# A change to a kernel

A Trainium2 kernel in Tile for eight cores. Each change is traced through the code before it is run; then its result is given, and at the end why.

## The inputs

From the reference program:

~~~python
kernel_name = 'mk_decoder_preln_d1_seqx_r4_f71488'
~~~

The reference program's inputs, by name, type and shape, before any split over the cores:

~~~text
x: bfloat16 [32, 256, 256]
ctx_1024: bfloat16 [32, 120, 256]
mask_1x1xSxS2_fk1: bfloat16 [1, 1, 256, 120]
L0_attn_Wq: bfloat16 [256, 256]
L0_attn_bq: bfloat16 [256]
L0_attn_Wk: bfloat16 [256, 256]
L0_attn_bk: bfloat16 [256]
L0_attn_Wv: bfloat16 [256, 256]
L0_attn_bv: bfloat16 [256]
L0_attn_Wo: bfloat16 [256, 256]
L0_attn_bo: bfloat16 [256]
L0_xattn_Wq: bfloat16 [256, 256]
L0_xattn_bq: bfloat16 [256]
L0_xattn_Wk: bfloat16 [256, 256]
L0_xattn_bk: bfloat16 [256]
L0_xattn_Wv: bfloat16 [256, 256]
L0_xattn_bv: bfloat16 [256]
L0_xattn_Wo: bfloat16 [256, 256]
L0_xattn_bo: bfloat16 [256]
L0_ffn_w_gate: bfloat16 [768, 256]
L0_ffn_w_up: bfloat16 [768, 256]
L0_ffn_w_down: bfloat16 [256, 768]
~~~

## The kernel

This version passes the check below. Lines that stand in the diff are not repeated here, as marked.

~~~python
# ... lines 1 to 3 stand in the diff
F32 = mybir.dt.float32
I16 = mybir.dt.int16
U16 = mybir.dt.uint16
ALU = mybir.AluOpType
ACTF = mybir.ActivationFunctionType
AX = mybir.AxisListType
CORES = ("core_a", "core_b", "hbm")
QMAX = 32767.0
def input_shard_spec():
    return {
        "x": (CORES, None, None),
        "ctx_1024": (CORES, None, None),
        "L0_ffn_w_gate": (CORES, None),
        "L0_ffn_w_up": (CORES, None),
        "L0_ffn_w_down": (CORES, None),
    }
def band_mask():
    m = np.zeros((128, 256), np.float32)
    for j in range(4):
        for o in range(64):
            own = 64 * (j % 2)
            prev = 64 * ((j + 1) % 2)
            for k in range(64):
                if k <= o:
                    m[own + k, 64 * j + o] = 1.0
# ... lines 29 to 105 stand in the diff
    gai_ap = yflat[:, 0:6144].bitcast(I16).rearrange("p (u n) -> p u n", u=6)
    g2_ap = yflat[:, 6144:12288].rearrange("p (u n) -> p u n", u=6)
    x3T = yflat[:, 12288:14336].rearrange("p (k n) -> p k n", k=2)
# ... lines 109 to 341 stand in the diff
        for q, pap in enumerate(parts):
            nc.vector.tensor_reduce(col[:, q:q + 1], pap, axis=AX.X, op=ALU.max)
# ... lines 344 to 351 stand in the diff
        pb = pg.tile([128, 16], F32, name="pgb")
        nc.tensor.matmul(pb[:], lhsT=onesrow[:], rhs=recv[i][:].rearrange("p r f -> p (r f)"), start=True, stop=True)
        g = T([128, n], F32, f"gmax{i}")
        nc.vector.tensor_reduce(g[:], pb[:].rearrange("p (r f) -> p f r", f=2)[:, 0:n, :], axis=AX.X, op=ALU.max)
        return g
    def scalar_chain(g, prior, nm):
        s = T([128, 1], F32, "s" + nm)
        inv = T([128, 1], F32, "i" + nm)
        if prior is None:
            nc.vector.tensor_scalar(s[:], g, 1.0 / QMAX, 1e-12, ALU.mult, ALU.max)
            nc.vector.reciprocal(inv[:], s[:])
            return s, inv
        fl = T([128, 1], F32, "f" + nm)
        nc.vector.reciprocal(fl[:], prior)
        nc.vector.tensor_scalar(fl[:], fl[:], 1e-12, None, ALU.mult)
        nc.vector.tensor_scalar(s[:], g, 1.0 / QMAX, fl[:], ALU.mult, ALU.max)
        nc.vector.reciprocal(inv[:], s[:])
        real = T([128, 1], F32, "r" + nm)
        nc.vector.tensor_tensor(real[:], s[:], prior, ALU.mult)
        return real, inv
    g0 = gmax(0, [pmax[:]])
    s_x, inv_x = scalar_chain(g0[:, 0:1], None, "x")
    xi = xi_ap
    xq = T([128, 2, 1024], BF, "xq")
    for th in range(2):
        sl = slice(th * 512, th * 512 + 512)
        nc.vector.tensor_scalar(xi[:, :, sl], x3T[:, :, sl], inv_x[:], None, ALU.mult)
        nc.vector.tensor_copy(xq[:, :, sl], xi[:, :, sl])
    up = T([128, 6, 1024], BF, "up")
# ... lines 381 to 388 stand in the diff
                wap = W2[:, wi * 12 + k * 6 + u, :, :].rearrange("p r i -> p (r i)")
                for th in range(2):
# ... lines 391 to 426 stand in the diff
        sl = slice(th * 256, th * 256 + 256)
        nc.vector.tensor_scalar(upi[:, :, sl], oo[:, :, sl], inv_o[:], None, ALU.mult)
        nc.vector.tensor_copy(oq[:, :, sl], upi[:, :, sl])
    for b in range(NB):
        pm = pf.tile([128, 2, 512], F32, name="ff")
        for t in range(2):
            for u in range(6):
# ... lines 434 to 440 stand in the diff
        eng = nc.sync if r % 2 else nc.scalar
        eng.dma_start(out=out[r * 4:(r + 1) * 4].rearrange("b (t p) d -> p b t d", p=128),
                      in_=yall[:, r, :].rearrange("p (b t d) -> p b t d", b=4, t=2))
    es.close()
~~~

## The check

Each version is built for the chip and then run in the instruction-level simulator with its race detector on. The run must end, and the outputs must be finite and agree with the reference within bounds. A version can fail by a data race, a semaphore race, a deadlock, NaN or inf, wrong values, a read of memory that it has not written, or a refusal by the build. The simulator fills memory that was never written with NaN and refuses most reads of bytes that still belong to an earlier tile. Tile gives a tile its slot at its first write; tiles of one tag take their slots in the order in which the code first writes them, while other ready work may be reordered; a deadlock over slots is found when the kernel is built.

## Change 1, to the kernel above

~~~diff
--- before.py
+++ after.py
@@ -1,3 +1,5 @@
+from contextlib import ExitStack
+import ml_dtypes
 import numpy as np
 from concourse import mybir, bass
 BF = mybir.dt.bfloat16
@@ -29,77 +31,91 @@
                 elif j > 0:
                     m[prev + k, 64 * j + o] = 1.0
     return m
+class Slots:
+    def __init__(self, tiles):
+        self.free = list(tiles)
+    def get(self):
+        while not self.free:
+            yield
+        return self.free.pop(0)
+    def put(self, t):
+        self.free.append(t)
+def drain(gen):
+    for _ in gen:
+        pass
 def kernel(tc, ins, outs):
     nc = tc.nc
     out = outs[0]
     NB, S, D, S2, H = 4, 256, 256, 120, 16
-    tab = np.zeros((128, 128 + 256), np.float32)
+    p = np.arange(128)
+    tab = np.zeros((128, 384), np.float32)
     tab[:, 0:128] = np.eye(128)
-    tab[:, 128:384] = band_mask()
-    table = nc.inline_tensor(tab, name="consts_tab")
-    p = np.arange(128)
-    tab2 = np.zeros((128, 128 + 2), np.float32)
+    tab[:, 128:384] = 1.0 - band_mask()
+    table = nc.inline_tensor(tab.astype(ml_dtypes.bfloat16), name="consts_tab")
+    tab2 = np.zeros((128, 130), np.float32)
     tab2[:, 0:128] = np.eye(128)
-    tab2[:, 128] = (p % 32 < 16)
-    tab2[:, 129] = (p % 32 >= 16)
+    tab2[:, 128] = p % 32 < 16
+    tab2[:, 129] = p % 32 >= 16
     table2 = nc.inline_tensor(tab2, name="consts_tab2")
-    from contextlib import ExitStack
     es = ExitStack()
     pool = es.enter_context(tc.sbuf_pool(name="persist", bufs=1))
     def T(shape, dt, name):
         return pool.tile(shape, dt, name=name)
-    xs = []
-    for b in range(NB):
-        t = T([128, 2, D], BF, f"x{b}")
-        nc.sync.dma_start(out=t[:], in_=ins["x"][b].rearrange("(t p) d -> p t d", p=128))
-        xs.append(t)
+    xall = T([128, NB, 2, D], BF, "xall")
+    nc.sync.dma_start(out=xall[:, 0], in_=ins["x"][0].rearrange("(t p) d -> p t d", p=128))
     cst = T([128, 384], BF, "cst")
-    nc.gpsimd.dma_start(cst[:], table[:])
+    nc.scalar.dma_start(cst[:], table[:])
     cst2 = T([128, 130], F32, "cst2")
-    nc.scalar.dma_start(cst2[:], table2[:])
-    ident = cst[:, 0:128]
-    band = cst[:, 128:384]
-    ident32 = cst2[:, 0:128]
-    even = cst2[:, 128:129]
-    odd = cst2[:, 129:130]
+    nc.gpsimd.dma_start(cst2[:], table2[:])
+    ident, band = cst[:, 0:128], cst[:, 128:384]
+    ident32, even, odd = cst2[:, 0:128], cst2[:, 128:129], cst2[:, 129:130]
     W = {}
-    for i, n in enumerate(["L0_attn_Wq", "L0_attn_Wk", "L0_attn_Wv", "L0_attn_Wo",
-                           "L0_xattn_Wq", "L0_xattn_Wk", "L0_xattn_Wv", "L0_xattn_Wo"]):
-        t = T([128, 2, D], BF, "w" + n)
-        eng = nc.scalar if i % 2 else nc.sync
-        eng.dma_start(out=t[:], in_=ins[n][:, :].rearrange("(k p) d -> p k d", p=128))
-        W[n] = t
-    bias_names = ["L0_attn_bq", "L0_attn_bk", "L0_attn_bv", "L0_xattn_bq", "L0_xattn_bk", "L0_xattn_bv"]
-    braw = T([128, 6, 2], BF, "braw")
-    for i, n in enumerate(bias_names):
-        nc.gpsimd.dma_start(braw[:, i, :], ins[n][:].rearrange("(k p) -> p k", p=128))
-    bias = T([128, 6, 2], F32, "bias")
-    nc.vector.tensor_copy(bias[:], braw[:])
-    bo = {}
-    for n in ["L0_attn_bo", "L0_xattn_bo"]:
-        t = T([128, D], BF, "bb" + n)
-        nc.gpsimd.dma_start(t[:], ins[n][:].partition_broadcast(128))
-        bo[n] = t
-    ctxs = []
-    for b in range(NB):
-        t = T([S2, D], BF, f"ctx{b}")
-        nc.scalar.dma_start(out=t[:], in_=ins["ctx_1024"][b])
-        ctxs.append(t)
+    def load_w(eng, n):
+        W[n] = T([128, 2, D], BF, "w" + n)
+        eng.dma_start(out=W[n][:], in_=ins[n][:, :].rearrange("(k p) d -> p k d", p=128))
+    braw = T([128, 4, 2], BF, "braw")
+    def load_b(eng, i, n):
+        eng.dma_start(braw[:, i, :], ins[n][:].rearrange("(k p) -> p k", p=128))
+    borow = T([1, 2, D], BF, "borow")
+    load_w(nc.scalar, "L0_attn_Wq")
+    load_w(nc.sync, "L0_attn_Wk")
+    load_b(nc.scalar, 0, "L0_attn_bq")
+    load_w(nc.sync, "L0_attn_Wv")
+    nc.sync.dma_start(out=xall[:, 1:4], in_=ins["x"][1:4].rearrange("b (t p) d -> p b t d", p=128))
+    load_b(nc.scalar, 1, "L0_attn_bv")
+    load_w(nc.sync, "L0_attn_Wo")
+    nc.scalar.dma_start(borow[:, 0, :], ins["L0_attn_bo"][:].unsqueeze(0))
+    ctxs = T([S2, NB, D], BF, "ctxs")
+    nc.sync.dma_start(out=ctxs[:], in_=ins["ctx_1024"][:].rearrange("b s d -> s b d"))
+    load_w(nc.scalar, "L0_xattn_Wk")
+    load_w(nc.sync, "L0_xattn_Wv")
     mk = T([128, 2, S2], BF, "mk")
     nc.sync.dma_start(mk[:], ins["mask_1x1xSxS2_fk1"][0, 0].rearrange("(t p) k -> p t k", p=128))
+    load_w(nc.sync, "L0_xattn_Wq")
+    load_b(nc.gpsimd, 2, "L0_xattn_bq")
+    load_b(nc.gpsimd, 3, "L0_xattn_bv")
+    nc.gpsimd.dma_start(borow[:, 1, :], ins["L0_xattn_bo"][:].unsqueeze(0))
+    load_w(nc.sync, "L0_xattn_Wo")
     wgu = T([96, 2, D], BF, "wgu")
-    nc.scalar.dma_start(wgu[:, 0, :], ins["L0_ffn_w_gate"][:, :])
-    nc.scalar.dma_start(wgu[:, 1, :], ins["L0_ffn_w_up"][:, :])
+    nc.sync.dma_start(wgu[:, 0, :], ins["L0_ffn_w_gate"][:, :])
+    nc.sync.dma_start(wgu[:, 1, :], ins["L0_ffn_w_up"][:, :])
     wdn = T([32, 768], BF, "wdn")
-    nc.scalar.dma_start(wdn[:], ins["L0_ffn_w_down"][:, :])
-    mh = T([128, 1], F32, "mhalf")
+    nc.sync.dma_start(wdn[:], ins["L0_ffn_w_down"][:, :])
+    mh = T([128, 2], F32, "mhalf")
     nc.gpsimd.memset(mh[:], -0.5)
     onesrow = T([1, 128], F32, "onesrow")
     nc.gpsimd.memset(onesrow[:], 1.0)
+    onesb = T([1, 128], BF, "onesb")
+    nc.gpsimd.memset(onesb[:], 1.0)
+    onescol = T([128, 1], F32, "onescol")
+    nc.gpsimd.memset(onescol[:], 1.0)
+    bias = T([128, 4, 2], F32, "bias")
     wsh = T([128, 576], BF, "wsh")
     WG = T([128, 8, 576], BF, "WG")
     recv = [T([1, 8, 2], F32, f"recv{i}") for i in range(4)]
     snd = [T([1, 2], F32, f"snd{i}") for i in range(4)]
+    for i in (0, 2, 3):
+        nc.gpsimd.memset(snd[i][:], 0.0)
     yT = T([128, 2048], BF, "ysend")
     yall = T([128, 8, 2048], BF, "yall")
     yflat = yall[:].rearrange("p r f -> p (r f)")
@@ -109,233 +125,386 @@
     xi_ap = yflat[:, 14336:16384].bitcast(I16).rearrange("p (k n) -> p k n", k=2)
     cc = es.enter_context(tc.collective(replica_groups=[list(range(8))],
                                         shared_outs=[WG[:], *[r[:] for r in recv], yall[:]], sems=6))
+    x2a = T([128, NB, 2, D], BF, "x2a")
+    rall = T([128, 2, NB, 2, 2, 8], F32, "rall")
+    pmax = T([128, NB], F32, "pmax")
     ps = ExitStack()
-    psc = ps.enter_context(tc.psum_pool(name="psc", bufs=2))
-    pmm = ps.enter_context(tc.psum_pool(name="pmm", bufs=2))
-    pav = ps.enter_context(tc.psum_pool(name="pav", bufs=2))
-    work = es.enter_context(tc.sbuf_pool(name="work", bufs=2))
-    def mmt(shape, dt):
-        return pmm.tile(shape, dt, name="mm")
+    ap = ps.enter_context(tc.sbuf_pool(name="attn", bufs=1))
+    pp = ps.enter_context(tc.psum_pool(name="pp", bufs=1))
+    SC = Slots([pp.tile([128, 2, 512], F32, name=f"sc{i}") for i in range(2)])
+    MM = Slots([pp.tile([128, 512], F32, name=f"mm{i}") for i in range(2)])
+    AV = Slots([pp.tile([128, 512], F32, name=f"av{i}") for i in range(2)])
+    PT = Slots([ap.tile([128, 2, 2, 256], BF, name=f"P{i}") for i in range(6)])
     def lpbq(src, P, n, outap, nm):
         nb = n // 32
         s3 = src.rearrange("p (b k) -> p b k", k=32)
-        amax = T([P, nb], F32, nm + "am")
+        amax = ap.tile([P, nb], F32, name=nm + "am")
         nc.vector.tensor_reduce(amax[:], s3, axis=AX.X, op=ALU.max, apply_absolute_value=True)
-        sc = T([P, nb], F32, nm + "sc")
+        sc = ap.tile([P, nb], F32, name=nm + "sc")
         nc.vector.tensor_scalar(sc[:], amax[:], 1.0 / 7.0, 1e-12, ALU.mult, ALU.max)
-        inv = T([P, nb], F32, nm + "inv")
+        inv = ap.tile([P, nb], F32, name=nm + "inv")
         nc.vector.reciprocal(inv[:], sc[:])
-        q = T([P, n], F32, nm + "q")
+        yield
+        q = ap.tile([P, n], F32, name=nm + "q")
         nc.gpsimd.tensor_tensor(q[:].rearrange("p (b k) -> p b k", k=32), s3,
                                 inv[:].unsqueeze(2).to_broadcast([P, nb, 32]), ALU.mult)
-        qi = T([P, n], I16, nm + "qi")
-        nc.gpsimd.tensor_scalar(qi[:], q[:], 7.0, -8.0, ALU.min, ALU.max)
-        nc.vector.tensor_tensor(outap.rearrange("p (b k) -> p b k", k=32), qi[:].rearrange("p (b k) -> p b k", k=32),
+        qi = ap.tile([P, n], I16, name=nm + "qi")
+        yield
+        nc.vector.tensor_scalar(qi[:], q[:], 7.0, -8.0, ALU.min, ALU.max)
+        yield
+        nc.gpsimd.tensor_tensor(outap.rearrange("p (b k) -> p b k", k=32), qi[:].rearrange("p (b k) -> p b k", k=32),
                                 sc[:].unsqueeze(2).to_broadcast([P, nb, 32]), ALU.mult)
-    wguq = T([96, 512], BF, "wguq")
-    wdnq = T([32, 768], BF, "wdnq")
-    lpbq(wgu[:].rearrange("p a d -> p (a d)"), 96, 512, wguq[:], "gu")
-    lpbq(wdn[:], 32, 768, wdnq[:], "dn")
-    pt = mmt([128, 1024], BF)
-    for a in range(4):
-        nc.tensor.transpose(pt[:, a * 96:(a + 1) * 96], wguq[:, a * 128:(a + 1) * 128], ident[0:96, 0:96])
-    nc.vector.tensor_copy(wsh[:, 0:384], pt[:, 0:384])
-    pt = mmt([128, 1024], BF)
-    wd4 = wdnq[:].rearrange("p (r u i) -> p u r i", r=8, u=6)
-    wdp = T([32, 6, 128], BF, "wdp")
-    nc.gpsimd.tensor_copy(wdp[:].rearrange("p u (r i) -> p u r i", r=8), wd4)
-    for u in range(6):
-        nc.tensor.transpose(pt[:, u * 32:(u + 1) * 32], wdp[:, u, :], ident[0:32, 0:32])
-    nc.vector.tensor_copy(wsh[:, 384:576], pt[:, 0:192])
-    winc = cc.remote_dma_broadcast_einops(WG[:], wsh[:], remote_sem=cc.sems[0], repeat="R p f -> S p R f")
-    negI = T([S2, S2], BF, "negI")
-    nc.scalar.mul(negI[:], ident[0:S2, 0:S2], -4.0e9)
-    maskT = T([S2, S], BF, "maskT")
-    pt = mmt([128, 1024], BF)
-    for t in range(2):
-        nc.tensor.transpose(pt[0:S2, t * 128:(t + 1) * 128], mk[:, t, :], ident)
-    nc.vector.tensor_copy(maskT[:], pt[0:S2, 0:256])
-    ctxT = T([128, 2, NB * S2], BF, "ctxT")
-    for b in range(NB):
-        pt = mmt([128, 1024], BF)
-        for k in range(2):
-            nc.tensor.transpose(pt[:, k * 120:(k + 1) * 120], ctxs[b][:, k * 128:(k + 1) * 128], ident[0:S2, 0:S2])
-        nc.vector.tensor_copy(ctxT[:, :, b * S2:(b + 1) * S2], pt[:, 0:240].rearrange("p (k s) -> p k s", k=2))
-    def evac_k(dst_e, dst_o, src, bk):
-        nc.vector.tensor_scalar(dst_e, src, bk, even, ALU.add, ALU.mult)
-        nc.vector.tensor_scalar(dst_o, src, bk, odd, ALU.add, ALU.mult)
-    KX = T([128, 2, 2, NB * S2], BF, "KX")
-    for c in range(2):
-        pm = mmt([128, 512], F32)
-        for k in range(2):
-            nc.tensor.matmul(pm[:, 0:480], lhsT=W["L0_xattn_Wk"][:, k, c * 128:(c + 1) * 128], rhs=ctxT[:, k, :],
-                             start=(k == 0), stop=(k == 1))
-        evac_k(KX[:, c, 0, :], KX[:, c, 1, :], pm[:, 0:480], bias[:, 4, c:c + 1])
-    VX = []
-    for b in range(NB):
-        v = T([S2, H, 17], BF, f"VX{b}")
-        pm = mmt([128, 512], F32)
-        for k in range(2):
-            nc.tensor.matmul(pm[0:S2, 0:256], lhsT=ctxT[:, k, b * S2:(b + 1) * S2], rhs=W["L0_xattn_Wv"][:, k, :],
-                             start=(k == 0), stop=(k == 1))
-        nc.gpsimd.memset(v[:, :, 16:17], 1.0)
-        nc.scalar.copy(v[:, :, 0:16], pm[0:S2, 0:256].rearrange("p (h d) -> p h d", h=H))
-        VX.append(v)
-    def ln_stats(src_tiles, nm):
-        mv = work.tile([128, 2, 2], F32, name="mv" + nm)
-        st = work.tile([128, 2, 6], F32, name="st" + nm)
+        yield
+    state = {}
+    negI = ap.tile([128, 128], BF, name="negI")
+    nc.vector.tensor_scalar(negI[:], ident, -4.0e9, None, ALU.mult)
+    def ffn_weights():
+        wguq = ap.tile([96, 512], BF, name="wguq")
+        wdnq = ap.tile([32, 768], BF, name="wdnq")
+        yield from lpbq(wgu[:].rearrange("p a d -> p (a d)"), 96, 512, wguq[:], "gu")
+        yield from lpbq(wdn[:], 32, 768, wdnq[:], "dn")
+        m = yield from MM.get()
+        pt = m[:].bitcast(BF)
+        for a in range(4):
+            nc.tensor.transpose(pt[:, a * 96:(a + 1) * 96], wguq[:, a * 128:(a + 1) * 128], ident[0:96, 0:96])
+        nc.vector.tensor_copy(wsh[:, 0:384], pt[:, 0:384])
+        MM.put(m)
+        yield
+        wdp = ap.tile([32, 6, 128], BF, name="wdp")
+        nc.gpsimd.tensor_copy(wdp[:].rearrange("p u (r i) -> p u r i", r=8),
+                              wdnq[:].rearrange("p (r u i) -> p u r i", r=8, u=6))
+        m = yield from MM.get()
+        pt = m[:].bitcast(BF)
+        for u in range(6):
+            nc.tensor.transpose(pt[:, u * 32:(u + 1) * 32], wdp[:, u, :], ident[0:32, 0:32])
+        nc.vector.tensor_copy(wsh[:, 384:576], pt[:, 0:192])
+        MM.put(m)
+        state["winc"] = cc.remote_dma_broadcast_einops(WG[:], wsh[:], remote_sem=cc.sems[0], repeat="R p f -> S p R f")
+    maskT = ap.tile([S2, S], BF, name="maskT")
+    KX = ap.tile([128, 2, 2, NB * S2], BF, name="KX")
+    VX = ap.tile([S2, NB, H, 17], BF, name="VX")
+    bos = ap.tile([1, 2, D], BF, name="bos")
+    bosb = ap.tile([128, 2, D], BF, name="bosb")
+    def bias_rows():
+        nc.vector.tensor_copy(bias[:], braw[:])
+        for i, wo in enumerate(("L0_attn_Wo", "L0_xattn_Wo")):
+            m = yield from MM.get()
+            for k in range(2):
+                nc.tensor.matmul(m[0:1, 0:256], lhsT=braw[:, 2 * i + 1, k:k + 1], rhs=W[wo][:, k, :],
+                                 start=(k == 0), stop=False)
+            nc.tensor.matmul(m[0:1, 0:256], lhsT=onesb[:, 0:1], rhs=borow[:, i, :], start=False, stop=True)
+            nc.vector.tensor_copy(bos[:, i, :], m[0:1, 0:256])
+            nc.tensor.matmul(m[:, 256:512], lhsT=onesb[:], rhs=bos[:, i, :], start=True, stop=True)
+            nc.vector.tensor_copy(bosb[:, i, :], m[:, 256:512])
+            MM.put(m)
+            yield
+    def cross_kv():
+        nc.gpsimd.memset(VX[:, :, :, 16:17], 1.0)
+        ctxT = ap.tile([128, 2, NB * S2], BF, name="ctxT")
+        for b in range(NB):
+            m = yield from MM.get()
+            pt = m[:].bitcast(BF)
+            for k in range(2):
+                nc.tensor.transpose(pt[:, k * 120:(k + 1) * 120], ctxs[:, b, k * 128:(k + 1) * 128], ident[0:S2, 0:S2])
+            nc.vector.tensor_copy(ctxT[:, :, b * S2:(b + 1) * S2], pt[:, 0:240].rearrange("p (k s) -> p k s", k=2))
+            MM.put(m)
+            yield
+        m = yield from MM.get()
+        pt = m[:].bitcast(BF)
         for t in range(2):
-            nc.vector.bn_stats(st[:, t, :], src_tiles[:, t, :])
-            nc.vector.bn_aggr(mv[:, t, :], st[:, t, :])
-        ve = work.tile([128, 2], F32, name="ve" + nm)
-        nc.vector.tensor_scalar(ve[:], mv[:, :, 1], 1e-5, None, ALU.add)
-        rs = work.tile([128, 2], F32, name="rs" + nm)
-        nc.gpsimd.tensor_tensor(rs[:], ve[:], mh[:].to_broadcast([128, 2]), ALU.pow)
-        return mv, rs
-    def ln_T(src, dst):
-        mv, rs = ln_stats(src, "a")
-        xn = work.tile([128, 2, D], BF, name="xn")
+            nc.tensor.transpose(pt[0:S2, t * 128:(t + 1) * 128], mk[:, t, :], ident)
+        nc.vector.tensor_copy(maskT[:], pt[0:S2, 0:256])
+        MM.put(m)
+        yield
+        for c in range(2):
+            m = yield from MM.get()
+            for k in range(2):
+                nc.tensor.matmul(m[:, 0:480], lhsT=W["L0_xattn_Wk"][:, k, c * 128:(c + 1) * 128], rhs=ctxT[:, k, :],
+                                 start=(k == 0), stop=(k == 1))
+            evac_k(KX[:, c, 0, :], KX[:, c, 1, :], m[:, 0:480])
+            MM.put(m)
+            yield
+        for bp in range(2):
+            m = yield from MM.get()
+            for bi in range(2):
+                b = 2 * bp + bi
+                for k in range(2):
+                    nc.tensor.matmul(m[0:S2, bi * 256:(bi + 1) * 256], lhsT=ctxT[:, k, b * S2:(b + 1) * S2],
+                                     rhs=W["L0_xattn_Wv"][:, k, :], start=(k == 0), stop=(k == 1))
+            nc.scalar.copy(VX[:, 2 * bp:2 * bp + 2, :, 0:16], m[0:S2, :].rearrange("p (b h d) -> p b h d", b=2, h=H))
+            MM.put(m)
+            yield
+    def evac_k(dst_e, dst_o, src):
+        nc.vector.tensor_scalar(dst_e, src, even, None, ALU.mult)
+        nc.vector.tensor_scalar(dst_o, src, odd, None, ALU.mult)
+    def ln(bt, src, dst):
+        nc_v = nc.vector
         for t in range(2):
-            nc.vector.tensor_scalar(xn[:, t, :], src[:, t, :], mv[:, t, 0:1], rs[:, t:t + 1], ALU.subtract, ALU.mult)
-        pt = mmt([128, 2, 512], BF)
+            nc_v.bn_stats(bt["st"][:, t, :], src[:, t, :])
+            nc_v.bn_aggr(bt["mv"][:, t, :], bt["st"][:, t, :])
+        nc_v.tensor_scalar(bt["ve"][:], bt["mv"][:, :, 1], 1e-5, None, ALU.add)
+        nc.gpsimd.tensor_tensor(bt["rs"][:], bt["ve"][:], mh[:], ALU.pow)
+        yield
+        for t in range(2):
+            nc_v.tensor_scalar(dst[:, t, :], src[:, t, :], bt["mv"][:, t, 0:1], bt["rs"][:, t:t + 1],
+                               ALU.subtract, ALU.mult)
+        yield
+    def transposed(src, dst, eng):
+        m = yield from MM.get()
+        pt = m[:].bitcast(BF).rearrange("p (k n) -> p k n", k=2)
         for t in range(2):
             for k in range(2):
-                nc.tensor.transpose(pt[:, k, t * 128:(t + 1) * 128], xn[:, t, k * 128:(k + 1) * 128], ident)
-        nc.vector.tensor_copy(dst, pt[:, :, 0:256])
-    def proj_T(w, rhs, c, N):
-        pm = mmt([128, 512], F32)
+                nc.tensor.transpose(pt[:, k, t * 128:(t + 1) * 128], src[:, t, k * 128:(k + 1) * 128], ident)
+        eng(dst, pt[:, :, 0:256])
+        MM.put(m)
+        yield
+    def proj(w, rhs, c):
+        m = yield from MM.get()
         for k in range(2):
-            nc.tensor.matmul(pm[:, 0:N], lhsT=w[:, k, c * 128:(c + 1) * 128], rhs=rhs[:, k, :],
+            nc.tensor.matmul(m[:, 0:256], lhsT=w[:, k, c * 128:(c + 1) * 128], rhs=rhs[:, k, :],
                              start=(k == 0), stop=(k == 1))
-        return pm[:, 0:N]
-    rall = T([128, 2, NB, 2, H], F32, "rall")
-    def finish_attn(b, which, O, bv, Wo, resid, dst):
-        aoT = work.tile([128, 2, 256], BF, name="aoT")
-        pt = mmt([128, 2, 512], BF)
+        return m
+    def q_proj(bt, which):
+        for c in range(2):
+            m = yield from proj(W[("L0_attn_Wq", "L0_xattn_Wq")[which]], bt["xnT"], c)
+            nc.scalar.activation(bt["Q"][:, c, :], m[:, 0:256], ACTF.Identity, bias=bias[:, 2 * which, c:c + 1])
+            MM.put(m)
+            yield
+    def normalise(b, which, c, o, ao):
+        r = rall[:, which, b, c]
+        o4 = o[:, 0:272].rearrange("p (t h d) -> p t h d", t=2, h=8)
+        nc.vector.reciprocal(r, o4[:, :, :, 16])
+        nc.vector.tensor_tensor(ao[:, :, c * 128:(c + 1) * 128].rearrange("p t (h d) -> p t h d", h=8),
+                                o4[:, :, :, 0:16], r.unsqueeze(3).to_broadcast([128, 2, 8, 16]), ALU.mult)
+    def add_bias_row(bt, which, src):
+        nc.gpsimd.tensor_tensor(bt["xr"][:], src[:], bosb[:, which, :].unsqueeze(1).to_broadcast([128, 2, D]), ALU.add)
+    def out_proj(bt, which, dst):
+        yield from transposed(bt["ao"], bt["aoT"][:], nc.scalar.copy)
+        m = yield from MM.get()
+        wo = W[("L0_attn_Wo", "L0_xattn_Wo")[which]]
         for t in range(2):
-            r = rall[:, which, b, t, :]
-            o3 = O[t][:].rearrange("p (h d) -> p h d", d=17)
-            nc.vector.reciprocal(r, o3[:, :, 16])
-            ao = work.tile([128, D], BF, name="ao")
-            nc.vector.tensor_tensor(ao[:].rearrange("p (h d) -> p h d", h=H), o3[:, :, 0:16],
-                                    r.unsqueeze(2).to_broadcast([128, H, 16]), ALU.mult)
+            pm = m[:, t * 256:(t + 1) * 256]
+            nc.tensor.matmul(pm, lhsT=ident, rhs=bt["xr"][:, t, :], start=True, stop=False)
             for k in range(2):
-                nc.tensor.transpose(pt[:, k, t * 128:(t + 1) * 128], ao[:, k * 128:(k + 1) * 128], ident)
-        for k in range(2):
-            nc.vector.tensor_scalar(aoT[:, k, :], pt[:, k, 0:256], bv[:, k:k + 1], None, ALU.add)
-        pm = mmt([128, 2, 256], F32)
+                nc.tensor.matmul(pm, lhsT=bt["aoT"][:, k, t * 128:(t + 1) * 128], rhs=wo[:, k, :],
+                                 start=False, stop=(k == 1))
+        nc.scalar.copy(dst, m[:].rearrange("p (t d) -> p t d", t=2))
+        MM.put(m)
+        yield
+    def self_scores(bt, c, gp):
+        sc = yield from SC.get()
+        for gi in range(2):
+            nc.tensor.matmul(sc[:, gi, :], lhsT=negI[:], rhs=band.unsqueeze(1).to_broadcast([128, 2, 256]),
+                             start=True, stop=False, skip_group_check=True)
+        for e in range(2):
+            for j in range(4):
+                for gi in range(2):
+                    rows = slice(32 * (2 * gp + gi), 32 * (2 * gp + gi) + 32)
+                    q0 = 64 * j if j != 1 else 0
+                    q1 = min(64 * j + 128, 256)
+                    half = 64 * (j % 2)
+                    nc.tensor.matmul(sc[half:half + 64, gi, e * 256 + q0:e * 256 + q1],
+                                     lhsT=bt["K"][rows, c, e, 64 * j:64 * j + 64], rhs=bt["Q"][rows, c, q0:q1],
+                                     start=False, stop=(e == 1 and j == 3), skip_group_check=True)
+        P = yield from PT.get()
+        nc.scalar.activation(P[:], sc[:].rearrange("p g (e q) -> p g e q", e=2), ACTF.Exp, scale=0.25)
+        SC.put(sc)
+        return P
+    def self_av(bt, c, gp, P, o):
+        o4 = o[:, 0:272].rearrange("p (t h d) -> p t h d", t=2, h=8)
+        for gi in range(2):
+            for e in range(2):
+                hh = 2 * (2 * gp + gi) + e
+                nc.tensor.matmul(o4[:, 0, hh, :], lhsT=P[:, gi, e, 0:128], rhs=bt["V"][:, 0, 8 * c + hh, :],
+                                 start=True, stop=True)
+        for gi in range(2):
+            for e in range(2):
+                hh = 2 * (2 * gp + gi) + e
+                for half, vi in ((0, 2), (64, 1)):
+                    nc.tensor.matmul(o4[half:half + 64, 1, hh, :], lhsT=P[:, gi, e, 128 + half:192 + half],
+                                     rhs=bt["V"][:, vi, 8 * c + hh, :], start=True, stop=True)
+        PT.put(P)
+    def cross_scores(b, bt, c, gp):
+        sc = yield from SC.get()
+        for gi in range(2):
+            nc.tensor.matmul(sc[0:S2, gi, :], lhsT=negI[0:S2, 0:S2], rhs=maskT[:].unsqueeze(1).to_broadcast([S2, 2, 256]),
+                             start=True, stop=False, skip_group_check=True)
+        for e in range(2):
+            for gi in range(2):
+                rows = slice(32 * (2 * gp + gi), 32 * (2 * gp + gi) + 32)
+                nc.tensor.matmul(sc[0:S2, gi, e * 256:(e + 1) * 256],
+                                 lhsT=KX[rows, c, e, b * S2:(b + 1) * S2], rhs=bt["Q"][rows, c, :],
+                                 start=False, stop=(e == 1), skip_group_check=True)
+        P = yield from PT.get()
+        nc.scalar.activation(P[0:S2], sc[0:S2].rearrange("p g (e q) -> p g e q", e=2), ACTF.Exp, scale=0.25)
+        SC.put(sc)
+        return P
+    def cross_av(b, c, gp, P, o):
+        o4 = o[:, 0:272].rearrange("p (t h d) -> p t h d", t=2, h=8)
+        for gi in range(2):
+            for e in range(2):
+                hh = 2 * (2 * gp + gi) + e
+                for t in range(2):
+                    nc.tensor.matmul(o4[:, t, hh, :], lhsT=P[0:S2, gi, e, t * 128:(t + 1) * 128],
+                                     rhs=VX[:, b, 8 * c + hh, :], start=True, stop=True)
+        PT.put(P)
+    UNITS = [(0, 0), (0, 1), (1, 0), (1, 1)]
+    def fast_attention(b, bt, which):
+        Ps = {}
+        o = None
+        for i in range(5):
+            if i < 4:
+                c, gp = UNITS[i]
+                Ps[i] = yield from (self_scores(bt, c, gp) if which == 0 else cross_scores(b, bt, c, gp))
+            yield
+            if i >= 1:
+                c, gp = UNITS[i - 1]
+                if gp == 0:
+                    o = yield from AV.get()
+                if which == 0:
+                    self_av(bt, c, gp, Ps[i - 1], o)
+                else:
+                    cross_av(b, c, gp, Ps[i - 1], o)
+                if gp == 1:
+                    normalise(b, which, c, o, bt["ao"])
+                    AV.put(o)
+    def safe_attention(b, bt, which, sw):
+        nk = S if which == 0 else S2
+        for c in range(2):
+            o = yield from AV.get()
+            o4 = o[:, 0:272].rearrange("p (t h d) -> p t h d", t=2, h=8)
+            for hh in range(8):
+                g, e = hh // 2, hh % 2
+                rows = slice(32 * g, 32 * g + 32)
+                for t in range(2):
+                    sc = yield from SC.get()
+                    key = bt["K"][rows, c, e, :] if which == 0 else KX[rows, c, e, b * S2:(b + 1) * S2]
+                    nc.tensor.matmul(sc[:, 0, 0:nk], lhsT=bt["Q"][rows, c, t * 128:(t + 1) * 128], rhs=key,
+                                     start=True, stop=True)
+                    s, s2, pr = sw["s"], sw["s2"], sw["p"]
+                    if which == 0:
+                        nc.vector.tensor_copy(s2[:, 0:nk], sc[:, 0, 0:nk])
+                        nc.gpsimd.affine_select(s[:, 0:nk], s2[:, 0:nk], pattern=[[-1, nk]], compare_op=ALU.is_ge,
+                                                fill=-4.0e30, base=128 * t, channel_multiplier=1)
+                        nc.gpsimd.affine_select(s2[:, 0:nk], s[:, 0:nk], pattern=[[1, nk]], compare_op=ALU.is_ge,
+                                                fill=-4.0e30, base=63 - 128 * t, channel_multiplier=-1)
+                    else:
+                        nc.vector.scalar_tensor_tensor(s2[:, 0:nk], mk[:, t, :], -4.0e9, sc[:, 0, 0:nk], ALU.mult, ALU.add)
+                    SC.put(sc)
+                    nc.vector.tensor_reduce(sw["m"][:], s2[:, 0:nk], axis=AX.X, op=ALU.max)
+                    nc.vector.tensor_scalar(sw["m"][:], sw["m"][:], -0.25, None, ALU.mult)
+                    nc.scalar.activation(pr[:, 0:nk], s2[:, 0:nk], ACTF.Exp, bias=sw["m"][:], scale=0.25)
+                    m = yield from MM.get()
+                    pt = m[:].bitcast(BF)
+                    kts = [(0, 128), (128, 256)] if which == 0 else [(0, S2)]
+                    for i, (k0, k1) in enumerate(kts):
+                        nc.tensor.transpose(pt[0:k1 - k0, i * 128:(i + 1) * 128], pr[:, k0:k1], ident)
+                        nc.vector.tensor_copy(sw["pT"][0:k1 - k0, i, :], pt[0:k1 - k0, i * 128:(i + 1) * 128])
+                    MM.put(m)
+                    for i, (k0, k1) in enumerate(kts):
+                        vv = bt["V"][:, i, 8 * c + hh, :] if which == 0 else VX[:, b, 8 * c + hh, :]
+                        nc.tensor.matmul(o4[:, t, hh, :], lhsT=sw["pT"][0:k1 - k0, i, :], rhs=vv,
+                                         start=(i == 0), stop=(i == len(kts) - 1))
+            normalise(b, which, c, o, bt["ao"])
+            AV.put(o)
+    def batch(b, bt, safe=None):
+        xb = xall[:, b]
+        yield from ln(bt, xb, bt["xn"])
+        yield from transposed(bt["xn"], bt["xnT"][:], nc.vector.tensor_copy)
+        add_bias_row(bt, 0, xb)
+        yield from q_proj(bt, 0)
+        for c in range(2):
+            m = yield from proj(W["L0_attn_Wk"], bt["xnT"], c)
+            evac_k(bt["K"][:, c, 0, :], bt["K"][:, c, 1, :], m[:, 0:256])
+            MM.put(m)
+            yield
+        V = bt["V"]
+        m = yield from MM.get()
         for t in range(2):
             for k in range(2):
-                nc.tensor.matmul(pm[:, t, :], lhsT=aoT[:, k, t * 128:(t + 1) * 128], rhs=Wo[:, k, :],
-                                 start=(k == 0), stop=(k == 1))
-        nc.vector.tensor_tensor(dst, pm[:], resid, ALU.add)
-    x1s, x2s = [], []
-    for b in range(NB):
-        xb = work.tile([128, 2, D], BF, name="xb")
-        nc.gpsimd.tensor_tensor(xb[:], xs[b][:], bo["L0_attn_bo"][:].unsqueeze(1).to_broadcast([128, 2, D]), ALU.add)
-        xnT = work.tile([128, 2, 256], BF, name="xnT")
-        ln_T(xs[b], xnT[:])
-        Q = work.tile([128, 2, 256], BF, name="Q")
-        K = work.tile([128, 2, 2, 256], BF, name="K")
-        for c in range(2):
-            pq = proj_T(W["L0_attn_Wq"], xnT, c, 256)
-            nc.scalar.activation(Q[:, c, :], pq, ACTF.Identity, bias=bias[:, 0, c:c + 1])
-            pk = proj_T(W["L0_attn_Wk"], xnT, c, 256)
-            evac_k(K[:, c, 0, :], K[:, c, 1, :], pk, bias[:, 1, c:c + 1])
-        V = work.tile([128, 3, H, 17], BF, name="V")
-        pm = mmt([128, 2, 256], F32)
-        for t in range(2):
-            for k in range(2):
-                nc.tensor.matmul(pm[:, t, :], lhsT=xnT[:, k, t * 128:(t + 1) * 128], rhs=W["L0_attn_Wv"][:, k, :],
-                                 start=(k == 0), stop=(k == 1))
-        nc.gpsimd.memset(V[:, :, :, 16:17], 1.0)
-        nc.scalar.copy(V[:, 0:2, :, 0:16], pm[:].rearrange("p t (h d) -> p t h d", h=H))
+                nc.tensor.matmul(m[:, t * 256:(t + 1) * 256], lhsT=bt["xnT"][:, k, t * 128:(t + 1) * 128],
+                                 rhs=W["L0_attn_Wv"][:, k, :], start=(k == 0), stop=(k == 1))
+        nc.scalar.copy(V[:, 0:2, :, 0:16], m[:].rearrange("p (t h d) -> p t h d", t=2, h=H))
+        MM.put(m)
         nc.gpsimd.tensor_copy(V[0:64, 2, :, :], V[0:64, 1, :, :])
         nc.gpsimd.tensor_copy(V[64:128, 2, :, :], V[64:128, 0, :, :])
-        O = [pav.tile([128, 272], F32, name="O") for _ in range(2)]
-        for c in range(2):
-            for gp in range(2):
-                sc = psc.tile([128, 2, 512], F32, name="sc")
-                for e in range(2):
-                    for j in range(4):
-                        for gi in range(2):
-                            g = 2 * gp + gi
-                            rows = slice(32 * g, 32 * g + 32)
-                            q0 = 64 * j if j != 1 else 0
-                            q1 = min(64 * j + 128, 256)
-                            half = 64 * (j % 2)
-                            nc.tensor.matmul(sc[half:half + 64, gi, e * 256 + q0:e * 256 + q1],
-                                             lhsT=K[rows, c, e, 64 * j:64 * j + 64], rhs=Q[rows, c, q0:q1],
-                                             start=True, stop=True)
-                P = work.tile([128, 2, 2, 256], BF, name="P")
-                nc.scalar.activation(P[:], sc[:].rearrange("p g (e q) -> p g e q", e=2), ACTF.Exp, scale=0.25)
-                nc.vector.tensor_tensor(P[:].rearrange("p g e q -> p (g e) q"), P[:].rearrange("p g e q -> p (g e) q"),
-                                        band.unsqueeze(1).to_broadcast([128, 4, 256]), ALU.mult)
-                for gi in range(2):
-                    for e in range(2):
-                        h = 8 * c + 2 * (2 * gp + gi) + e
-                        for j in range(4):
-                            vi = (0, 0, 2, 1)[j]
-                            half = 64 * (j % 2)
-                            nc.tensor.matmul(O[j // 2][half:half + 64, h * 17:h * 17 + 17],
-                                             lhsT=P[:, gi, e, 64 * j:64 * j + 64], rhs=V[:, vi, h, :],
-                                             start=True, stop=True)
-        x1 = work.tile([128, 2, D], BF, name="x1")
-        finish_attn(b, 0, O, bias[:, 2, :], W["L0_attn_Wo"], xb[:], x1[:])
-        x1s.append(x1)
-        xb2 = work.tile([128, 2, D], BF, name="xb2")
-        nc.gpsimd.tensor_tensor(xb2[:], x1[:], bo["L0_xattn_bo"][:].unsqueeze(1).to_broadcast([128, 2, D]), ALU.add)
-        xnT2 = work.tile([128, 2, 256], BF, name="xnT2")
-        ln_T(x1, xnT2[:])
-        Q2 = work.tile([128, 2, 256], BF, name="Q2")
-        for c in range(2):
-            pq = proj_T(W["L0_xattn_Wq"], xnT2, c, 256)
-            nc.scalar.activation(Q2[:, c, :], pq, ACTF.Identity, bias=bias[:, 3, c:c + 1])
-        O = [pav.tile([128, 272], F32, name="O") for _ in range(2)]
-        for c in range(2):
-            for gp in range(2):
-                sc = psc.tile([128, 2, 512], F32, name="sc")
-                for gi in range(2):
-                    nc.tensor.matmul(sc[0:S2, gi, :], lhsT=negI[:], rhs=maskT[:].unsqueeze(1).to_broadcast([S2, 2, 256]),
-                                     start=True, stop=False, skip_group_check=True)
-                for e in range(2):
-                    for gi in range(2):
-                        g = 2 * gp + gi
-                        rows = slice(32 * g, 32 * g + 32)
-                        nc.tensor.matmul(sc[0:S2, gi, e * 256:(e + 1) * 256],
-                                         lhsT=KX[rows, c, e, b * S2:(b + 1) * S2], rhs=Q2[rows, c, :],
-                                         start=False, stop=(e == 1), skip_group_check=True)
-                P = work.tile([128, 2, 2, 256], BF, name="P")
-                nc.scalar.activation(P[0:S2], sc[0:S2].rearrange("p g (e q) -> p g e q", e=2), ACTF.Exp, scale=0.25)
-                for gi in range(2):
-                    for e in range(2):
-                        h = 8 * c + 2 * (2 * gp + gi) + e
-                        for t in range(2):
-                            nc.tensor.matmul(O[t][:, h * 17:h * 17 + 17],
-                                             lhsT=P[0:S2, gi, e, t * 128:(t + 1) * 128], rhs=VX[b][:, h, :],
-                                             start=True, stop=True)
-        x2 = T([128, 2, D], BF, f"x2{b}")
-        finish_attn(b, 1, O, bias[:, 5, :], W["L0_xattn_Wo"], xb2[:], x2[:])
-        x2s.append(x2)
-    cc.wait_inc(cc.sems[0], winc, acquire=[WG[:]])
+        yield
+        yield from (safe_attention(b, bt, 0, safe) if safe else fast_attention(b, bt, 0))
+        yield from out_proj(bt, 0, bt["x1"][:])
+        yield from ln(bt, bt["x1"], bt["xn"])
+        yield from transposed(bt["xn"], bt["xnT"][:], nc.vector.tensor_copy)
+        add_bias_row(bt, 1, bt["x1"])
+        yield from q_proj(bt, 1)
+        yield from (safe_attention(b, bt, 1, safe) if safe else fast_attention(b, bt, 1))
+        yield from out_proj(bt, 1, x2a[:, b])
+        yield from ln(bt, x2a[:, b], bt["xn"])
+        nc.vector.tensor_reduce(pmax[:, b:b + 1], bt["xn"][:].rearrange("p t d -> p (t d)"), axis=AX.X, op=ALU.max,
+                                apply_absolute_value=True)
+        yield from transposed(bt["xn"], x3T[:, :, b * 256:(b + 1) * 256], nc.scalar.copy)
+    def batch_tiles(b):
+        bt = {}
+        for n, shape, dt in (("st", [128, 2, 6], F32), ("mv", [128, 2, 2], F32), ("ve", [128, 2], F32),
+                             ("rs", [128, 2], F32), ("xn", [128, 2, D], BF), ("xnT", [128, 2, 256], BF),
+                             ("Q", [128, 2, 256], BF), ("K", [128, 2, 2, 256], BF), ("V", [128, 3, H, 17], BF),
+                             ("ao", [128, 2, D], BF), ("aoT", [128, 2, 256], BF), ("x1", [128, 2, D], BF),
+                             ("xr", [128, 2, D], BF)):
+            bt[n] = ap.tile(shape, dt, name=f"{n}_{b}")
+        nc.gpsimd.memset(bt["V"][:, :, :, 16:17], 1.0)
+        return bt
+    bts = [batch_tiles(b) for b in range(NB)]
+    STAGGER = 11
+    pending = [(0, batch(0, bts[0])), (3, bias_rows()), (5, cross_kv()), (14, ffn_weights())]
+    pending += [(STAGGER * b, batch(b, bts[b])) for b in range(1, NB)]
+    tick, active = 0, []
+    while pending or active:
+        active += [g for t0, g in pending if t0 <= tick]
+        pending = [(t0, g) for t0, g in pending if t0 > tick]
+        active = [g for g in active if next(g, "end") != "end"]
+        tick += 1
+    rflat = rall[:].rearrange("p a b c t h -> p (a b c t h)")
+    ok = T([128, 256], F32, "ok")
+    okc = T([128, 1], F32, "okc")
+    nc.vector.tensor_scalar(ok[:], rflat, 1e-35, None, ALU.is_gt)
+    nc.vector.scalar_tensor_tensor(ok[:], rflat, 1e30, ok[:], ALU.is_lt, ALU.mult)
+    nc.vector.tensor_reduce(okc[:], ok[:], axis=AX.X, op=ALU.add)
+    m = MM.free.pop(0)
+    nc.tensor.matmul(m[0:1, 0:1], lhsT=okc[:], rhs=onescol[:], start=True, stop=True)
+    flag = T([1, 1], mybir.dt.int32, "flag")
+    nc.vector.tensor_scalar(flag[:], m[0:1, 0:1], 128.0 * 256 - 0.5, None, ALU.is_lt)
+    MM.put(m)
+    bad = nc.values_load(flag[:], min_val=0, max_val=1)
+    with tc.If(bad > 0):
+        with tc.sbuf_pool(name="safe", bufs=1) as sp:
+            sw = {"s": sp.tile([128, 256], F32, name="ss"), "s2": sp.tile([128, 256], F32, name="ss2"),
+                  "p": sp.tile([128, 256], BF, name="sp"), "pT": sp.tile([128, 2, 128], BF, name="spT"),
+                  "m": sp.tile([128, 1], F32, name="sm")}
+            for b in range(NB):
+                drain(batch(b, bts[b], sw))
+    cc.wait_inc(cc.sems[0], state["winc"], acquire=[WG[:]])
     W2 = T([128, 24, 8, 16], BF, "W2")
     nc.gpsimd.tensor_copy(W2[:], WG[:, :, 0:384].rearrange("p r (a i) -> p a r i", i=16))
-    pmax = T([128, NB], F32, "pmax")
-    for b in range(NB):
-        mv, rs = ln_stats(x2s[b], "c")
-        xn = work.tile([128, 2, D], BF, name="xn3")
-        for t in range(2):
-            nc.vector.tensor_scalar(xn[:, t, :], x2s[b][:, t, :], mv[:, t, 0:1], rs[:, t:t + 1], ALU.subtract, ALU.mult)
-        nc.vector.tensor_reduce(pmax[:, b:b + 1], xn[:].rearrange("p t d -> p (t d)"), axis=AX.X, op=ALU.max,
-                                apply_absolute_value=True)
-        pt = mmt([128, 2, 512], BF)
-        for t in range(2):
-            for k in range(2):
-                nc.tensor.transpose(pt[:, k, t * 128:(t + 1) * 128], xn[:, t, k * 128:(k + 1) * 128], ident)
-        nc.scalar.copy(x3T[:, :, b * 256:(b + 1) * 256], pt[:, :, 0:256])
     ps.close()
+    pool = es.enter_context(tc.sbuf_pool(name="ffn", bufs=1))
+    work = es.enter_context(tc.sbuf_pool(name="work", bufs=2))
     pf = es.enter_context(tc.psum_pool(name="pf", bufs=3))
     pg = es.enter_context(tc.psum_pool(name="pg", bufs=1))
+    class Fold:
+        def __init__(self, nm):
+            self.r = T([128, 1024], BF, "fold" + nm)
+            self.first = None
+            self.n = 0
+        def add(self, ap_):
+            t = self.r if self.n == 0 else work.tile([128, 1024], BF, name="absv")
+            nc.vector.tensor_scalar(t[:].bitcast(I16), ap_.bitcast(I16), 0x7FFF, None, ALU.bitwise_and)
+            if self.n:
+                nc.vector.tensor_tensor(self.r[:], self.r[:], t[:], ALU.max)
+            self.n += 1
+        def done(self):
+            w = 512
+            while w >= 128:
+                nc.vector.tensor_tensor(self.r[:, 0:w], self.r[:, 0:w], self.r[:, w:2 * w], ALU.max)
+                w //= 2
+            return self.r[:, 0:128]
     def gmax(i, parts):
         n = len(parts)
         col = T([128, n], F32, f"gcol{i}")
@@ -344,8 +513,6 @@
         pt = pg.tile([1, 512], F32, name="pgt")
         for q in range(n):
             nc.tensor.transpose(pt[0:1, q * 128:(q + 1) * 128], col[:, q:q + 1], ident32)
-        if n == 1:
-            nc.gpsimd.memset(snd[i][:], 0.0)
         nc.vector.tensor_reduce(snd[i][:, 0:n], pt[0:1, 0:n * 128].rearrange("p (q k) -> p q k", q=n), axis=AX.X, op=ALU.max)
         inc = cc.remote_dma_broadcast_einops(recv[i][:], snd[i][:], remote_sem=cc.sems[1 + i], repeat="R p f -> S p R f")
         cc.wait_inc(cc.sems[1 + i], inc, acquire=[recv[i][:]])
@@ -381,8 +548,8 @@
     ga = T([128, 6, 1024], BF, "ga")
     accs = []
     for wi, dst in ((1, up), (0, ga)):
-        acc = T([128, 6], F32, f"acc{wi}")
-        accs.append(acc)
+        fold = Fold(f"up{wi}")
+        accs.append(fold)
         for u in range(6):
             pm = pf.tile([128, 2, 512], F32, name="ff")
             for k in range(2):
@@ -391,36 +558,36 @@
                     nc.tensor.matmul(pm[:, th, :], lhsT=wap, rhs=xq[:, k, th * 512:(th + 1) * 512],
                                      start=(k == 0), stop=(k == 1))
             nc.scalar.copy(dst[:, u, :], pm[:].rearrange("p a b -> p (a b)"))
-            nc.vector.tensor_reduce(acc[:, u:u + 1], dst[:, u, :], axis=AX.X, op=ALU.max, apply_absolute_value=True)
-    g1 = gmax(1, [accs[0][:], accs[1][:]])
+            fold.add(dst[:, u, :])
+    g1 = gmax(1, [accs[0].done(), accs[1].done()])
     s_u, inv_u = scalar_chain(g1[:, 0:1], s_x[:], "u")
     s_g, inv_g = scalar_chain(g1[:, 1:2], s_x[:], "g")
     upi = T([128, 6, 1024], I16, "upi")
     gai = gai_ap
     g2 = g2_ap
-    acc2 = T([128, 6], F32, "acc2")
+    acc2 = Fold("a2")
     for u in range(6):
         nc.vector.tensor_scalar(gai[:, u, :], ga[:, u, :], inv_g[:], None, ALU.mult)
-        sf = work.tile([128, 1024], F32, name="sf")
+        sf = work.tile([128, 1024], BF, name="sf")
         nc.scalar.activation(sf[:], gai[:, u, :], ACTF.Sigmoid, scale=s_g[:])
         sgu = work.tile([128, 1024], U16, name="sgu")
         nc.vector.tensor_scalar(sgu[:], sf[:], 65536.0, None, ALU.mult)
         nc.vector.tensor_tensor(g2[:, u, :], gai[:, u, :], sgu[:], ALU.mult)
-        nc.vector.tensor_reduce(acc2[:, u:u + 1], g2[:, u, :], axis=AX.X, op=ALU.max, apply_absolute_value=True)
+        acc2.add(g2[:, u, :])
         nc.vector.tensor_scalar(upi[:, u, :], up[:, u, :], inv_u[:], None, ALU.mult)
-    gm2 = gmax(2, [acc2[:]])
+    gm2 = gmax(2, [acc2.done()])
     sg16 = T([128, 1], F32, "sg16")
     nc.vector.tensor_scalar(sg16[:], s_g[:], 1.0 / 65536.0, None, ALU.mult)
     s_2, inv_2 = scalar_chain(gm2[:, 0:1], sg16[:], "2")
     s_2u = T([128, 1], F32, "s2u")
     nc.vector.tensor_tensor(s_2u[:], s_2[:], s_u[:], ALU.mult)
     oo = up
-    acc3 = T([128, 6], F32, "acc3")
+    acc3 = Fold("a3")
     for u in range(6):
         nc.vector.tensor_scalar(gai[:, u, :], g2[:, u, :], inv_2[:], None, ALU.mult)
         nc.vector.tensor_tensor(oo[:, u, :], gai[:, u, :], upi[:, u, :], ALU.mult)
-        nc.vector.tensor_reduce(acc3[:, u:u + 1], oo[:, u, :], axis=AX.X, op=ALU.max, apply_absolute_value=True)
-    gm3 = gmax(3, [acc3[:]])
+        acc3.add(oo[:, u, :])
+    gm3 = gmax(3, [acc3.done()])
     s_o, inv_o = scalar_chain(gm3[:, 0:1], s_2u[:], "o")
     oq = ga
     for th in range(4):
@@ -434,7 +601,7 @@
                 nc.tensor.matmul(pm[:, t, 0:256], lhsT=oq[:, u, b * 256 + t * 128:b * 256 + (t + 1) * 128],
                                  rhs=WG[:, :, 384 + 32 * u:384 + 32 * u + 32], start=(u == 0), stop=(u == 5))
         nc.vector.scalar_tensor_tensor(yT[:, b * 512:(b + 1) * 512].rearrange("p (t d) -> p t d", t=2), pm[:, :, 0:256],
-                                       s_o[:], x2s[b][:], ALU.mult, ALU.add)
+                                       s_o[:], x2a[:, b], ALU.mult, ALU.add)
     inc = cc.remote_dma_broadcast_einops(yall[:], yT[:], remote_sem=cc.sems[5], repeat="R p f -> S p R f")
     cc.wait_inc(cc.sems[5], inc, acquire=[yall[:]])
     for r in range(8):
~~~

### Trace

1. The diff, in order.
 - Imports: `ExitStack`, `ml_dtypes`.
 - `Slots`, `drain`: a Python free list with generators. Constants: band inverted, table in bf16.
 - Loads: `xall`, `ctxs`, `borow`, four-row `braw`; queues changed; key biases gone.
 - New `onesb`, `onescol`, `bias` [128,4,2]; `snd` memsets moved up.
 - PSUM: fixed tiles `sc0-1`, `mm0-1`, `av0-1`; six `P` tiles in pool `attn`.
 - `lpbq`, weight packing, bias rows, cross K/V and the batches become generators, driven by a tick loop.
 - Score masks by matmul; output bias and residual by matmul; `rall` reshaped.
 - Range flag and a `tc.If` fallback.
 - `ps.close()`, then pools `ffn` and `work`; `Fold` replaces the max reductions; `sf` becomes bf16.
 - The residual of the last stage reads `x2a`.

2. Constants and loads. `cst` is bf16 and its table is now bf16, so the scalar queue does no cast; the Trainium skill (DMA: Bandwidth & Descriptors) ties casts to GpSimd. `cst2` is float32 on both sides. `xall[:, 1:4]` is [128,3,2,256] on both sides. `borow[:, 0, :]` is [1,256] against an unsqueezed vector. These agree.

3. PSUM space. `sc` is 2 x 1024 float32, so 2 banks each, 4 in all; `mm` takes 2 and `av` 2: 8 banks, which exactly fills the memory. After `ps.close()`, `pf` takes 3 x 2 and `pg` has two names, 2 banks: 8 again. This fits.

4. Self-score mask. Does each allowed cell receive its score and each forbidden cell the penalty? `negI` times the inverted band starts each bank with 0 or -4e9 over 128 partitions and 512 columns. For half 0, j=0 covers queries 0..127 and j=2 covers 128..255. For half 64, j=1 covers 0..191 and j=3 covers 192..255. Every cell gets exactly one score added per e, and the opening matmul has already set its bits. Closed by `q0 = 64 * j if j != 1 else 0`.

5. Values for self attention. Queries 128..191 see block 2 in rows 0..63 and block 1 in rows 64..127. `V[0:64, 2]` copies `V[0:64, 1]` (block 2) and `V[64:128, 2]` copies `V[64:128, 0]` (block 1), used with `(0, 2)`. Queries 192..255 use `V[:,1]`, blocks 2 and 3. This is correct.

6. Dropped biases. A key bias adds a term that is equal for all keys of one query, so softmax cancels it. The value bias goes through Wo: `braw[:, 2 * i + 1, k:k + 1]` is row 1 (attn_bv) for i=0 and row 3 (xattn_bv) for i=1, as loaded by `load_b(nc.scalar, 1, ...)` and `load_b(nc.gpsimd, 3, ...)`. The arithmetic is right, provided that `bosb` and `bias` are written before use.

7. Slots. Can `get` spin for ever in Python? An `mm` tile is taken and put back with no yield between them, so one is always free. An `av` tile is held from unit 0 to unit 1 of a head group. `P` tiles: a batch holds at most two at a time. A batch lasts roughly 30 ticks and the stagger is 11, so about three batches are active and about two of them are in attention at once. Six `P` tiles suffice, and no spin appears.

8. Who writes `bias` and `bosb` before the first read? The writers are in `bias_rows`: `nc.vector.tensor_copy(bias[:], braw[:])` and `nc.vector.tensor_copy(bosb[:, i, :], m[:, 256:512])`. The schedule is `pending = [(0, batch(0, bts[0])), (3, bias_rows()), ...`. Batch 0 by hand:
 - tick 0: `ln` emits the statistics and the pow, then yields.
 - tick 1: `ln` emits the two `tensor_scalar` into `xn`, then yields.
 - tick 2: `ln` returns; `transposed` takes `mm0` without a yield, emits four transposes and the copy to `xnT`, then yields.
 - tick 3: `transposed` returns; `add_bias_row(bt, 0, xb)` is emitted, then `q_proj` c=0 with its activation, then a yield.

9. Does `bias_rows` get ahead of batch 0 in tick 3? `active += [g for t0, g in pending if t0 <= tick]` appends it behind batch 0, and `active = [g for g in active if next(g, "end") != "end"]` advances in list order. Batch 0 therefore emits first. Its GpSimd add reads `bosb[:, which, :]` and its activation reads `bias[:, 2 * which, c:c + 1]`, both before any instruction has written these tiles.

10. Could an earlier printed line fill them? `bias = T([128, 4, 2], F32, "bias")` and `bosb = ap.tile([128, 2, D], BF, name="bosb")` only create them; no memset and no DMA names either. The DMAs fill `braw` and `borow`, other tiles.

11. Could Tile put the copy ahead of the read? Dependencies come from the traced access order. A read traced first gets no producer, and the later copy is at best a write after a read, which must follow it. The tile also gets its slot only at its first write, so the traced read has neither data nor a slot. The fault holds on every schedule.

12. Are other readers late enough? Batch 1 starts at tick 11, after `bias_rows` has emitted its two passes at ticks 3 and 4. `cross_kv` starts at 5 and emits four transposed contexts, the mask, two key halves and two value pairs, nine ticks, to 13. Batch 0 reaches cross attention near tick 20, so `KX`, `VX` and `maskT` are written in time. Only batch 0's self stage is early: `bosb[:, 0]` and bias row 0, first column half (the second half is read at tick 4, after the copy of tick 3).

13. The rest. `state["winc"]` is set by `ffn_weights` before the wait, because the tick loop empties all generators. `pool` is rebound after `ps.close()`, so `T` then allocates in `ffn`, while `W2` stays in `persist`. `Fold.add` writes `self.r` on its first call, so no fold reads an empty tile. `snd` rows 0, 2 and 3 are memset, and row 1 gets both columns. These close.

14. Weighing. One fault is certain: at tick 3 batch 0 reads `bosb` and `bias`, and their writers are emitted later in the same tick. The forecast is a read of memory never written, met when batch 0's output bias row or query bias is consumed. NaN in the outputs would be only the consequence; a build complaint about a tile without a slot is the lesser alternative.

Verdict before the run: it reads memory that it has not written, or goes out of bounds (chance of passing: 4 in 100).

### Result

The version read memory that it had not written, or went out of bounds.

~~~text
concourse.bass_interp.WorkerFailure: Worker process crashed during simulation: 1 (exit code 1), 2 (exit code 1), 3 (exit code 1), 4 (exit code 1), 5 (exit code 1), 6 (exit code 1), 7 (exit code 1), 8 (exit code 1)
Worker 1 raised RuntimeError: Attempt to read data for sbuf tensor bosb_191 (id: 54) accessed memory that's uninitialized
(The other workers' errors are in this exception's `raised`, and on stderr.)
~~~

## Trying a fix

Step 9 found it: the message names `bosb`, which batch 0's `add_bias_row` reads at tick 3 before `bias_rows` emits its copy; `bias` has the same slip. The writer must start one tick earlier. Only the `3` in `(3, bias_rows())` is at fault.

~~~diff
--- before.py
+++ after.py
@@ -454,5 +454,5 @@
     bts = [batch_tiles(b) for b in range(NB)]
     STAGGER = 11
-    pending = [(0, batch(0, bts[0])), (3, bias_rows()), (5, cross_kv()), (14, ffn_weights())]
+    pending = [(0, batch(0, bts[0])), (2, bias_rows()), (5, cross_kv()), (14, ffn_weights())]
     pending += [(STAGGER * b, batch(b, bts[b])) for b in range(1, NB)]
     tick, active = 0, []
~~~

At tick 2 `bias_rows` emits the copies to `bias` and `bosb[:, 0]`, before both reads of tick 3; `bosb[:, 1]` follows at tick 3, long before cross attention. Each `mm` tile is still returned without a yield, so no slot count changes. The remaining risk is a fault hidden so far: in the `tc.If` fallback, in the shared buffers, or in the values, where `sf` in bf16 may round to 1.0 before the scaling to uint16. Chance of passing: 70 in 100.

The patched version was refused by the build.

~~~text
(TensorTensor: I-524)Source Kernel "test_kernel:timed_kernel"File "kernel.py",line 155 [INTERNAL_ERROR] [NCC_IBIR766] Instruction I-524 (TensorTensor) cannot run on engine Pool: the Pool engine does not support a mixed int/float TensorTensor (in0=int16, in1=float32). This is an instruction-specific engine requirement. Please check if the opcode is allowed to run on this engine with this exact instruction configuration. - Please open a support ticket at https:/issues/new. You may also be able to obtain more information using the 'XLA_IR_DEBUG' and 'XLA_HLO_DEBUG' environment variables.
~~~

### A second try, on top of the first

The uninitialised read no longer shows; the version is now refused by the build, over a second fault that the first one hid. The message says that I-524, a TensorTensor, cannot run on Pool with in0=int16 and in1=float32. In `lpbq` the last product reads `qi`, declared `I16`, and `sc`, declared `F32`, and change 1 moved it from `nc.vector` to `nc.gpsimd`. The `q` product in the same helper stays legal on Pool, since `s3` is bfloat16 and `inv` float32, both float. The other printed Pool products and sums are float on both inputs: the `pow` in `ln` and the sum in `add_bias_row`. A repair can give this one mixed product an engine that takes it. The kernel before the change ran it on the vector engine, and both `lpbq` calls share the line, so restoring that engine there covers the gate/up and down weights.

~~~diff
--- before.py
+++ after.py
@@ -153,5 +153,5 @@
         nc.vector.tensor_scalar(qi[:], q[:], 7.0, -8.0, ALU.min, ALU.max)
         yield
-        nc.gpsimd.tensor_tensor(outap.rearrange("p (b k) -> p b k", k=32), qi[:].rearrange("p (b k) -> p b k", k=32),
+        nc.vector.tensor_tensor(outap.rearrange("p (b k) -> p b k", k=32), qi[:].rearrange("p (b k) -> p b k", k=32),
                                 sc[:].unsqueeze(2).to_broadcast([P, nb, 32]), ALU.mult)
         yield
~~~

The vector engine took the same int16 by float32 product in the passing kernel, so this refusal should go. Operands, shapes and yields stay the same, and Tile orders the new engine's accesses; no slot or byte count moves. The rounding of `qi`, now done on the vector engine by the change, is an integer cast that could differ slightly. Another refusal or a value fault further on, such as `sf` in bf16, remains possible. Chance of passing: 77 in 100.

The patched version passed the check.

The runs confirm both mends: the uninitialised read went with the first, the refusal with the second. The patch cures both faults, but was not run on a chip. It gives up the move to Pool of one `lpbq` product. "The writer must start one tick earlier" is too strong: a wait in batch 0 would serve too. "Only the `3` in `(3, bias_rows())` is at fault" holds for the uninitialised read alone, and the hidden fault lay in none of the places that the first try named. The order still rests on fixed start ticks; an explicit wait would also secure `cross_kv`'s tiles.

## Why change 1 failed

The deciding rule is the check's: a version can fail by a read of memory that it has not written. The order of accesses is the order in which the generators emit them, so a writer emitted later in the same tick gives the read no producer. Before the change straight-line code protected these lines: `nc.vector.tensor_copy(bias[:], braw[:])` and the DMAs that filled `bo` stood ahead of the batch loop.

The runs showed a second, independent fault. The build does not let Pool run a TensorTensor product with in0=int16 and in1=float32. Before the change that product in `lpbq` was on `nc.vector`, and the Pool `tensor_tensor` calls had float inputs.

On the chip, by inference, the first fault would make the add take whatever bytes lay in SBUF, and so would the activation that reads the query bias. This was not run on a chip.

The trace in hindsight. The forecast was right. Step 9 decided it, with steps 10 and 14. The simulator reached the read and named the tensor's memory, so step 14's lesser alternative, a build complaint about a tile without a slot, did not come. The result does not show that the whole build accepted the version: the Pool refusal, over a line that the first patch had not touched, came only once the read was mended.

The trace missed that second fault. Step 1 lists `lpbq` only as becoming a generator, and step 13's "These close" never weighs the engines that the change swapped inside it.

The slip on `bias` that step 9 names is gone in the patched version too, since its copy is emitted at tick 2.

To carry over. When straight-line emission becomes generators interleaved by a tick loop, count the ticks of each reader and writer, including list order within a tick, and check that every shared tile's writer is emitted before its first reader. Where a line also changes engine, check its input dtypes against what that engine takes.
